# A change to a kernel

A Trainium2 kernel in raw Bass. Each change is traced through the code before it is run; then its result is given, and at the end why.

## The inputs

From the reference program:

~~~python
kernel_name = 'mk_flamingo_gated_d1_seqx_r8_7691e2'
~~~

The reference program's inputs, by name, type and shape:

~~~text
x: float32 [8, 56, 128]
ctx_1024: float32 [8, 1500, 128]
g_xattn: float32 [1]
g_ffn: float32 [1]
L0_xattn_w_q: float32 [128, 128]
L0_xattn_w_k: float32 [128, 128]
L0_xattn_w_v: float32 [128, 128]
L0_xattn_w_o: float32 [128, 128]
L0_ffn_gate_w: float32 [8, 128]
L0_ffn_gate_up_w: float32 [8, 1024, 128]
L0_ffn_down_w: float32 [8, 128, 512]
~~~

## The kernel

This version passes the check below. Parts that the changes do not touch are left out, as marked.

~~~python
from contextlib import ExitStack
import concourse.bass as bass
from concourse import mybir
B, TQ, D = 8, 56, 128
TK = 1500
H, HD = 16, 8
E, F = 8, 512
EPS = 1e-5
SCALE = HD ** -0.5
TOK = B * TQ
NR = 4
RT = TOK // NR
KT = -(-TK // 128)
LAST = TK - 128 * (KT - 1)
KPAD = 128 * KT
NCH = 3
CK = 512
PARTS = [(0, CK), (CK, TK - CK)]
G, GC = 4, 4 * TQ
NP, PC = 8, 2 * TQ
SC = H * TQ
VP = 17
VW = VP * (NP - 1) + 32
HP = NP // 2
MR = 96
KR = MR + 2 * HP
MOVES = 16 * 3
NU = 2 * B
RUN = 6
RUNS = KT // RUN
DEN, LATER, ROWS_BANK = 6, 10, 1
LAST_RUNS = [(0, 4), (4, 9), (9, KT)]
PV_ALL = RUNS * (NU - 1) + len(LAST_RUNS)
FIRST_EXP = 3
FIRST_NORM = 3
UM = NCH * HP
AHEAD = 3
RING = UM + 3
RING0 = UM + AHEAD
TAIL = 10
NB = 3
FT = F // 128
OWN = (NR - 1) * RT
LOGITS_MADE, COMB_MADE = 9, 18
ROWS = 128
def chunk(n):
    return CK * n, min(CK, TK - CK * n)
# ... lines 48 to 53 left out
def flamingo_block(nc, x, ctxT, g_attn, g_ffn, wqT, wkT, wvT, wo, gwT, guT, dnT, out):
    f32, f32r = mybir.dt.float32, mybir.dt.float32r
    ALU, ACT, AX = mybir.AluOpType, mybir.ActivationFunctionType, mybir.AxisListType
    with ExitStack() as stack:
        def sb(name, shape, dt=f32):
            return stack.enter_context(nc.sbuf_tensor(name, shape, dt))
        def pb(name, shape):
            return stack.enter_context(nc.psum_tensor(name, shape, f32))
        def sem(name):
            return stack.enter_context(nc.semaphore(name))
# ... lines 64 to 72 left out
        o_sb = sb("o_sb", [128, 2 * PC])
        o_norm = sb("o_norm", [128, NR, 4, 2, TQ])
        inv_den = sb("inv_den", [128, 2 * PC])
# ... lines 76 to 91 left out
        minus_half = sb("minus_half", [RT, NR])
        gates = sb("gates", [128, 2])
        tanh_g = sb("tanh_g", [128, 2])
        ident = sb("ident", [128, 128])
        head_mask3 = sb("head_mask3", [128, G, 4])
        head_mask = sb("head_mask", [128, 4])
        den_sel = sb("den_sel", [128, 128])
        row_mask = sb("row_mask", [ROWS, NP])
        pair_mask = sb("pair_mask", [2 * HP, HP])
        scratch = sb("scratch", [128, 1])
        expert_now = sb("expert_now", [ROWS, 2, 128], f32r)
        before = sb("before", [RT, E, E])
        logits = sb("logits", [RT, NR, E])
# ... lines 105 to 116 left out
        GATE, UP, DOWN = range(3)
# ... lines 118 to 132 left out
        max_ps = pb("max_ps", [128, 3, 512])
        o_ps = pb("o_ps", [128, 512])
# ... lines 135 to 153 left out
        q_done, q_high_saved, q_low_saved, q_full_saved, q_rest_saved = map(
            sem, ("q_done", "q_high_saved", "q_low_saved", "q_full_saved", "q_rest_saved"))
# ... lines 156 to 158 left out
        blank_ready, ident_ready, rows_ready, heads_ready = map(sem, ("blank_ready", "ident_ready", "rows_ready", "heads_ready"))
        scores_done, exp_done, pv_done = map(sem, ("scores_done", "exp_done", "pv_done"))
        max_done, max_taken = map(sem, ("max_done", "max_taken"))
        nm_step, rows_made = map(sem, ("nm_step", "rows_made"))
        rows_done = sem("rows_done")
        o_saved, o_norm_ready = map(sem, ("o_saved", "o_norm_ready"))
        ln_step, tanh_ready = map(sem, ("ln_step", "tanh_ready"))
        wo_done, x1_ready = map(sem, ("wo_done", "x1_ready"))
        logits_done, logits_exp, router_step, comb_ready = map(sem, ("logits_done", "logits_exp", "router_step", "comb_ready"))
        combT_done, combT_saved = map(sem, ("combT_done", "combT_saved"))
        select_ready, bc_done, xe_full, xe_high, xe_ready, x_split = map(sem, ("select_ready", "bc_done", "xe_full", "xe_high", "xe_ready", "x_split"))
        weights_high, weights_low, zeros_ready = map(sem, ("weights_high", "weights_low", "zeros_ready"))
        gate_done, up_done, gelu_ready, hact_full, hact_high, hact_ready, down_done = map(
# ... lines 172 to 174 left out
        def bc(ap, shape):
            return ap.to_broadcast(shape)
        def nxt(i, par, k):
            return i + (par + k) // 2, (par + k) % 2
        def batch(i, par):
            return 2 * i + par
        def unit(i, par, h):
            return 4 * i + 2 * par + h
        def ring(u, k):
            return RING0 + RING * u + k
        def ahead(i, par, h, k):
            i1, par1 = nxt(i, par, (h + k) // 2)
            return i1, par1, (h + k) % 2
# ... lines 188 to 192 left out
        def weights_of(kind, e):
            return [gu_sb[:, e, 0:F], gu_sb[:, e, F:2 * F], dn_sb[:, e, :, :].rearrange("p j d -> p (j d)")][kind]
        def block_diagonal(eng, b, par, h):
            src = q_parts[:, 2 * h:2 * h + 2, bass.ds(TQ * b, TQ)].bitcast(f32).unsqueeze(2)
            mask = head_mask[0:MR, :].unsqueeze(1).unsqueeze(3)
            return eng.tensor_tensor(qx[0:MR, par, 2 * h:2 * h + 2, :].rearrange("p g (h c) -> p g h c", h=4),
                                     bc(src, [MR, 2, 4, TQ]), bc(mask, [MR, 2, 4, TQ]), ALU.mult)
# ... lines 200 to 207 left out
            def move_unit(par, h):
                for g in range(2):
                    move_keys(sp, par, h, g, (0, TK), kx_loaded[2 * par + h][g])
# ... lines 211 to 242 left out
            def load_expert(e):
                sp.dma_start(gu_sb[:, e, :], guT[:, e, :]).then_inc(ffn_loaded, 16)
                sp.dma_start(dn_sb[:, e, :, :], dnT[:, e, :, :]).then_inc(ffn_loaded, 16)
# ... lines 246 to 256 left out
        def _(pool):
            steps = [0]
            def serial(ins):
                steps[0] += 1
                ins.then_inc(pool_step, 1)
                pool.wait_ge(pool_step, steps[0])
# ... lines 263 to 269 left out
            nc.gpsimd.affine_select(out=row_mask[:, :], in_=row_mask[:, :], compare_op=ALU.not_equal,
                                    fill=1.0, base=-NP, pattern=[[-1, NP]], channel_multiplier=1).then_inc(rows_ready, 1)
            serial(nc.gpsimd.memset(head_mask3[:, :, :], 1.0))
            serial(nc.gpsimd.affine_select(out=head_mask3[:, :, :], in_=head_mask3[:, :, :], compare_op=ALU.is_ge,
# ... lines 274 to 277 left out
            pool.wait_ge(var_ready, 1)
            nc.gpsimd.tensor_tensor(rstd[:, :], var_eps[:, :], minus_half[:, :], ALU.pow).then_inc(rstd_ready, 1)
            def ones_rows(slot):
                nc.gpsimd.memset(kx[MR:128, slot, :, :].bitcast(f32), 1.0).then_inc(kx_ones, 1)
                pool.wait_ge(kx_ones, slot + 1)
            pool.wait_ge(xn_ready, NR)
            ones_rows(0)
            serial(nc.gpsimd.memset(pair_mask[:, :], 0.0))
            for r in (0, HP):
                serial(nc.gpsimd.affine_select(out=pair_mask[:, :], in_=pair_mask[:, :], compare_op=ALU.not_equal,
                                               fill=1.0, base=-r, pattern=[[-1, HP]], channel_multiplier=1))
            serial(nc.gpsimd.memset(den_sel[:, :], 0.0))
            sel = den_sel[:, :].rearrange("k (j m) -> k j m", j=4)
            serial(nc.gpsimd.affine_select(out=sel, in_=sel, compare_op=ALU.not_equal, fill=1.0,
                                           base=-16, pattern=[[-32, 4], [0, 32]], channel_multiplier=1))
            serial(nc.gpsimd.memset(before[:, :, :], 1.0))
            nc.gpsimd.affine_select(out=before[:, :, :], in_=before[:, :, :], compare_op=ALU.is_ge, fill=0.0,
                                    base=-1, pattern=[[1, E], [-1, E]], channel_multiplier=0).then_inc(consts, 1)
            def stage(b, par, h):
                block_diagonal(nc.gpsimd, b, par, h).then_inc(qx_ready, 1)
            def k_rest(b, par, n):
                start, size = chunk(n)
                pool.wait_ge(k_saved, 2 * (NCH * b + n + 1))
                nc.gpsimd.tensor_tensor(k_low[:, par, start:start + size], k_full[:, start:start + size],
                                        k_high[:, par, start:start + size].bitcast(f32), ALU.subtract
                                        ).then_inc(k_low_saved, 1)
            pool.wait_ge(consts, 1)
            for g in (2, 3):
                pool.wait_ge(q_full_saved, g - 1)
                if g == 3:
                    pool.wait_ge(q_rest_saved, 1)
                low = q_parts[64:MR, g, :]
                nc.gpsimd.tensor_tensor(low, q_full[g - 2], low.bitcast(f32), ALU.subtract).then_inc(q_rest_saved, 1)
            pool.wait_ge(mask_ready, 1)
            pool.wait_ge(q_low_saved, 2)
# ... lines 313 to 320 left out
            k_rest(1, 1, 1)
            k_rest(1, 1, 2)
            pool.wait_ge(k_low_saved, 2 * NCH)
            ones_rows(2)
            ones_rows(3)
            serial(nc.gpsimd.memset(combT[:, :].bitcast(f32), 0.0))
            def normalise(i, par, h, turn=RING + DEN):
                u = unit(i, par, h)
                half = "p (s c) -> p s c"
                pool.wait_ge(max_taken, ring(u, turn) + 1)
                nc.gpsimd.tensor_tensor(o_norm[:, i, 2 * h:2 * h + 2, par, :],
                                        o_sb[:, PC * h:PC * h + PC].rearrange(half, s=2),
                                        inv_den[:, PC * h:PC * h + PC].rearrange(half, s=2), ALU.mult
                                        ).then_inc(o_norm_ready, 1)
            def body(i, par):
                b = batch(i, par)
                pool.wait_ge(scores_done, KT * 2 * b + 1)
                stage(b + 1, 1 - par, 1)
                k_rest(b + 2, par, 0)
                pool.wait_ge(scores_done, KT * (2 * b + 1))
                stage(b + 2, par, 0)
                k_rest(b + 2, par, 1)
# ... lines 343 to 356 left out
            def split_weights(kind, e, made):
                nc.gpsimd.tensor_copy(weight_parts[:, kind, e, 0, :], weights_of(kind, e)).then_inc(weights_high, 1)
                weights_rest(kind, e, e, made)
            def select(e, par):
                nc.gpsimd.tensor_copy(expert_now[:, par, :], bc(row_mask[:, e].unsqueeze(1), [ROWS, 128])).then_inc(select_ready, 1)
            pool.wait_ge(ffn_loaded, 16 * (1 + 2 * E))
            pool.wait_ge(scores_done, KT * (NU - 2))
            split_weights(GATE, 0, 1)
            normalise(3, 0, 1)
            pool.wait_ge(nm_step, 3 * NU)
            split_weights(GATE, 1, 2)
            pool.wait_ge(var_ready, 2)
            nc.gpsimd.tensor_tensor(rstd[:, 0:NR - 1], var_eps[:, 0:NR - 1], minus_half[:, 0:NR - 1], ALU.pow
                                    ).then_inc(rstd_ready, 1)
            pool.wait_ge(xn_ready, 2 * NR - 1)
            split_weights(UP, 0, 3)
            split_weights(DOWN, 0, 4)
            normalise(3, 1, 0, TAIL)
            pool.wait_ge(var_ready, 3)
            nc.gpsimd.tensor_tensor(rstd[:, NR - 1:NR], var_eps[:, NR - 1:NR], minus_half[:, NR - 1:NR], ALU.pow
                                    ).then_inc(rstd_ready, 1)
            pool.wait_ge(rows_ready, 1)
            weights_rest(GATE, 2, 0, 5)
            def expert(i, par):
# ... lines 381 to 399 left out
        def _(act):
# ... lines 401 to 405 left out
            def k_copy(b, par, n, bank, whole=True):
                start, size = chunk(n)
                act.wait_ge(k_done, NCH * b + n + 1)
                nc.scalar.activation(k_high[:, par, start:start + size], bank[:, 0:size], ACT.Copy
                                     ).then_inc(k_saved, 1 if whole else 2)
                if whole:
                    nc.scalar.activation(k_full[:, start:start + size], bank[:, 0:size], ACT.Copy).then_inc(k_saved, 1)
            def keys_moved(i, par):
                for h in range(2):
                    for g in range(2):
                        act.wait_ge(kx_loaded[2 * par + h][g], MOVES * (i + 1))
            def v_copy(b, par, n):
                act.wait_ge(v_done, 3 * b + n + 1)
                dst = v_sb[:, par, 4 * n:4 * n + 4, 0:VP * NP].rearrange("k t (p c) -> k t p c", p=NP)[:, :, :, 0:16]
                src = misc_ps[:, :].rearrange("k (t p c) -> k t p c", t=4, p=NP)
                nc.scalar.activation(dst, src, ACT.Copy).then_inc(v_saved, 1)
            def exp_tile(i, par, h, t, banks=None):
                bank = banks[t % len(banks)] if banks else score_ps[:, t % 3, :]
                act.wait_ge(scores_done, KT * unit(i, par, h) + t + 1)
                nc.scalar.activation(probs[:, (KT * h + t) % 8, :], bank[:, 0:SC // 2],
                                     ACT.Exp, scale=SCALE).then_inc(exp_done, 1)
            def o_copy(i, par, h, attended=None):
                u = unit(i, par, h)
                act.wait_ge(o_norm_ready, u + FIRST_NORM - 1)
                act.wait_ge(pv_done, RUNS * (u + 1) if attended is None else attended)
                nc.scalar.activation(o_sb[:, PC * h:PC * h + PC], o_ps[:, PC * h:PC * h + PC], ACT.Copy
                                     ).then_inc(o_saved, 1)
            def q_copy(g):
                act.wait_ge(q_done, g + 1)
                nc.scalar.activation(q_parts[:, g, :], q_banks[g][0:MR, 0:TOK], ACT.Copy).then_inc(q_high_saved, 1)
            k_copy(0, 0, 0, score_ps[:, 0, :], whole=False)
            act.wait_ge(xT_done, 1)
            nc.scalar.activation(xnT[:, :], misc_ps[:, 0:TOK], ACT.Copy).then_inc(xT_saved, 1)
            k_copy(0, 0, 1, score_ps[:, 1, :], whole=False)
# ... lines 440 to 444 left out
            for g in (2, 3):
                nc.scalar.activation(q_full[g - 2], q_banks[g][64:MR, 0:TOK], ACT.Copy).then_inc(q_full_saved, 1)
            act.wait_ge(cleared, 2)
            for n in range(NCH):
                v_copy(0, 0, n)
            act.wait_ge(g_loaded, 32)
            nc.scalar.activation(tanh_g[:, :], gates[:, :], ACT.Tanh).then_inc(tanh_ready, 1)
            act.wait_ge(q_rest_saved, 2)
            for n in range(NCH):
                k_copy(1, 1, n, score_ps[:, n, :])
            v_copy(1, 1, 0)
            def evacuate(i, par, h, c):
                b = batch(i, par)
                if c == 1:
                    v_copy(b + 1, 1 - par, 1 + h)
                elif h == 1 and c == 2:
                    act.wait_ge(pv_done, RUNS * (2 * b + 1) + 1)
                    v_copy(b + 2, par, 0)
                else:
                    if h == 0 and c == 0:
                        keys_moved(i, par)
                        act.wait_ge(k_low_saved, NCH * (b + 2))
                    k_copy(b + 2, par, 2 if h else c // 2, misc_ps)
            def attention(i, par, h, jobs=(evacuate, evacuate, evacuate)):
                for t in range(RUN):
                    exp_tile(i, par, h, t)
                if jobs[0]:
                    jobs[0](i, par, h, 0)
                if jobs[1]:
                    jobs[1](i, par, h, 1)
                for t in range(RUN, KT):
                    exp_tile(i, par, h, t)
                if jobs[2]:
                    jobs[2](i, par, h, 2)
                o_copy(i, par, h)
            def last_values(i, par, h, c):
                v_copy(B - 1, 1, 1 + c)
# ... lines 482 to 490 left out
            o_copy(3, 1, 0)
            for t in range(KT):
                exp_tile(3, 1, 1, t, last_banks)
            act.wait_ge(xT_done, 2)
            nc.scalar.activation(xnT[:, 0:OWN], early_xT_ps[:, 0:OWN], ACT.Copy).then_inc(xT_saved, 1)
            nc.scalar.activation(x_high[:, 0:OWN], early_xT_ps[:, 0:OWN], ACT.Copy).then_inc(xT_saved, 1)
            o_copy(3, 1, 1, PV_ALL)
            def weights_copy(kind, e, par):
                nc.scalar.activation(weight_parts[:, kind, par, 0, :], weights_of(kind, e), ACT.Copy).then_inc(weights_high, 1)
            def gelu(e, par, j, banks=gate_banks):
                act.wait_ge(gate_done, FT * e + j + 1)
                nc.scalar.activation(gelu_sb[:, par, j, :], banks[j % len(banks)][:, 0:TOK], ACT.Gelu).then_inc(gelu_ready, 1)
            act.wait_ge(ffn_loaded, 16 * (1 + 2 * E))
            act.wait_ge(xT_done, 3)
            nc.scalar.activation(xnT[:, OWN:TOK], xT_ps[:, OWN:TOK], ACT.Copy).then_inc(xT_saved, 1)
            nc.scalar.activation(x_high[:, OWN:TOK], xT_ps[:, OWN:TOK], ACT.Copy).then_inc(xT_saved, 1)
            act.wait_ge(router_step, LOGITS_MADE)
            nc.scalar.activation(pr[:, :, :], logits[:, :, :], ACT.Exp).then_inc(logits_exp, 1)
            nc.scalar.activation(scratch[:, :], tanh_g[:, 0:1], ACT.Gelu)
            act.wait_ge(pv_done, PV_ALL)
            for e in range(2):
                for j in range(FT):
                    gelu(e, e, j, first_banks[e])
            weights_copy(GATE, 2, 0)
            act.wait_ge(combT_done, 1)
            nc.scalar.activation(combT[0:2 * E, :], max_ps[0:2 * E, 1, 0:TOK], ACT.Copy).then_inc(combT_saved, 1)
            def expert(i, par, split_down=True, split_gate=True):
                e = batch(i, par)
                def hact_copy(j):
                    act.wait_ge(hact_full, FT * e + j + 1)
                    nc.scalar.activation(hact_parts[:, j, 0, :], hact[:, j, :], ACT.Copy).then_inc(hact_high, 1)
# ... lines 522 to 545 left out
        def _(dve):
            ln = [0]
            def layer_norm(src, turn, first, end, between=None):
                for r in range(first, end):
                    nc.vector.bn_stats(stats[:, r, :], src[:, r, :]).then_inc(ln_step, 1)
                    ln[0] += 1
                dve.wait_ge(ln_step, ln[0])
                for r in range(first, end):
                    nc.vector.bn_aggr(mean_var[:, r, :], stats[:, r, :]).then_inc(ln_step, 1)
                    ln[0] += 1
                dve.wait_ge(ln_step, ln[0])
                nc.vector.tensor_scalar(var_eps[:, first:end], mean_var[:, first:end, 1], EPS, None, ALU.add
                                        ).then_inc(var_ready, 1)
                if between:
                    between()
                dve.wait_ge(rstd_ready, turn)
                for r in range(first, end):
                    nc.vector.tensor_scalar(xn[:, r, :], src[:, r, :], mean_var[:, r, 0:1], rstd[:, r:r + 1],
                                            ALU.subtract, ALU.mult).then_inc(xn_ready, 1)
            def attended(turn, first, end, between=None):
                for r in range(first, end):
                    dve.wait_ge(wo_done, r + 1)
                    nc.vector.scalar_tensor_tensor(x1[:, r, :], token_banks[r][0:RT, :], tanh_g[0:RT, 0:1],
                                                   x_sb[:, r, :], ALU.mult, ALU.add).then_inc(x1_ready, 1)
                dve.wait_ge(x1_ready, end)
                layer_norm(x1, turn, first, end, between)
            def k_rest(b, n, bank):
                start, size = chunk(n)
                dve.wait_ge(k_saved, 2 * (NCH * b + n + 1))
                nc.vector.tensor_tensor(k_low[:, 0, start:start + size], bank[:, 0:size],
                                        k_high[:, 0, start:start + size].bitcast(f32), ALU.subtract
                                        ).then_inc(k_low_saved, 1)
            def take_max(turn, bank, n, first=False, turns=1):
                p, c = max_product(n, first)
                size = chunk(c)[1]
                dve.wait_ge(max_done, turn + 1)
                nc.vector.reduce_max(part_max[:, p, c:c + 1], max_ps[0:PC, bank, 0:size],
                                     AX.X).then_inc(max_taken, turns)
            def negate_max(v, taken):
                dve.wait_ge(max_taken, taken)
                nc.vector.tensor_reduce(neg_max[:, :], part_max[:, :, :], AX.X, ALU.max, negate=True).then_inc(nm_step, 1)
                dve.wait_ge(nm_step, 3 * v + 1)
                nc.vector.tensor_copy(neg_max_parts[:, 0, :], neg_max[:, :]).then_inc(nm_step, 1)
                dve.wait_ge(nm_step, 3 * v + 2)
                nc.vector.tensor_tensor(neg_max_parts[:, 1, :], neg_max[:, :], neg_max_parts[:, 0, :].bitcast(f32),
                                        ALU.subtract).then_inc(nm_step, 1)
                dve.wait_ge(nm_step, 3 * v + 3)
            def max_rows(v, bank, par, h):
                dve.wait_ge(rows_done, v + 1)
                dst = qx[MR:KR, par, 2 * h:2 * h + 2, :].rearrange("r g (p c) -> r (g p) c", p=2)
                full = [2 * HP, HP, PC]
                nc.vector.tensor_tensor(dst, bc(max_ps[0:2 * HP, bank, 0:PC].unsqueeze(1), full),
                                        bc(pair_mask[:, :].unsqueeze(2), full), ALU.mult).then_inc(rows_made, 1)
            def invert(u, h, turn, bank):
                dve.wait_ge(o_norm_ready, u + FIRST_NORM - 1)
                dve.wait_ge(max_done, turn + 1)
                nc.vector.reciprocal(inv_den[:, PC * h:PC * h + PC], max_ps[:, bank, 0:PC]).then_inc(max_taken, 1)
            nc.vector.memset(blank, 0.0).then_inc(blank_ready, 1)
            nc.vector.memset(scratch[:, :], 0.0).then_inc(scratch_ready, 1)
            nc.vector.memset(ctx_sb[:, 0, TK:KPAD], 0.0).then_inc(o_norm_ready, 1)
            nc.vector.memset(ctx_sb[:, 1, TK:KPAD], 0.0).then_inc(o_norm_ready, FIRST_NORM - 1)
            nc.vector.memset(o_sb[:, PC:2 * PC], 1.0).then_inc(o_saved, 1)
            values = v_sb[:, :, :, 0:VP * NP].rearrange("k a t (p c) -> k (a t) p c", p=NP)
            nc.vector.memset(values[:, :, :, VP - 1:VP], 1.0).then_inc(cleared, 1)
            nc.vector.memset(v_sb[:, :, :, VP * NP:VW], 1.0).then_inc(cleared, 1)
            dve.wait_ge(x_loaded, 16)
            def add_masks():
                dve.wait_ge(heads_ready, 1)
                nc.vector.tensor_reduce(head_mask[:, :], head_mask3[:, :, :].rearrange("p g h -> p h g"), AX.X,
                                        ALU.add).then_inc(mask_ready, 1)
# ... lines 616 to 625 left out
            k_rest(0, 2, score_ps[:, 2, :])
            dve.wait_ge(mask_ready, 1)
            dve.wait_ge(q_low_saved, 2)
            block_diagonal(nc.vector, 0, 0, 0).then_inc(qx_ready, 1)
            for n in range(UM):
                take_max(n, n % 3, n, first=True)
            negate_max(0, UM)
            take_max(UM, 0, 0)
            max_rows(0, 2, 0, 0)
            take_max(UM + 1, 1, 1)
            take_max(UM + 2, 2, 2)
            def attention(i, par, h):
                u = unit(i, par, h)
                for n in range(RUN):
                    take_max(ring(u, n), n % 3, AHEAD + n)
                invert(u - 1, 1 - h, ring(u, DEN), DEN % 3)
                for n in range(RUN + AHEAD, UM):
                    take_max(ring(u, n - 2), (n - 2) % 3, n)
                negate_max(u + 1, ring(u, LATER))
                for n in range(AHEAD):
                    take_max(ring(u, LATER + n), (LATER + n) % 3, n, turns=3 if n == AHEAD - 1 else 1)
                max_rows(u + 1, ROWS_BANK, *ahead(i, par, h, 1)[1:])
            def last_but_one(u):
                for n in range(DEN):
                    take_max(ring(u, n), n % 3, AHEAD + n)
                invert(u - 1, 1, ring(u, DEN), DEN % 3)
                for n in range(DEN + 1, TAIL):
                    take_max(ring(u, n), n % 3, AHEAD + n - 1)
                negate_max(u + 1, ring(u, TAIL))
                max_rows(u + 1, ROWS_BANK, 1, 1)
            with dve.Fori(0, B // 2 - 1) as i:
                attention(i, 0, 0)
                attention(i, 0, 1)
                attention(i, 1, 0)
                attention(i, 1, 1)
            attention(3, 0, 0)
            attention(3, 0, 1)
            last_but_one(NU - 2)
            dve.wait_ge(tanh_ready, 1)
            attended(2, 0, NR - 1, lambda: invert(NU - 2, 0, ring(NU - 2, TAIL), 0))
            nc.vector.memset(zeros.bitcast(f32), 0.0).then_inc(zeros_ready, 1)
            def x_rest(first, end, saved):
                dve.wait_ge(xT_saved, saved)
                nc.vector.tensor_tensor(x_low[:, first:end], xnT[:, first:end], x_high[:, first:end].bitcast(f32),
                                        ALU.subtract).then_inc(x_split, 1)
            x_rest(0, OWN, 3)
            invert(NU - 1, 1, ring(NU - 2, TAIL + 1), 1)
            dve.wait_ge(max_taken, ring(NU - 2, TAIL + 1) + 1)
            nc.vector.tensor_tensor(o_norm[:, NR - 1, 2:4, 1, :], o_sb[:, PC:2 * PC].rearrange("p (s c) -> p s c", s=2),
                                    inv_den[:, PC:2 * PC].rearrange("p (s c) -> p s c", s=2), ALU.mult
                                    ).then_inc(o_norm_ready, 1)
            steps = [0]
            def serial(ins):
                steps[0] += 1
                ins.then_inc(router_step, 1)
                dve.wait_ge(router_step, steps[0])
# ... lines 682 to 714 left out
            def x_expert_full(e, par):
                dve.wait_ge(bc_done, e + 1)
                nc.vector.tensor_tensor(x_expert, max_ps[:, par, 0:TOK], xnT[:, :], ALU.mult).then_inc(xe_full, 1)
            def x_expert_copy(e, par):
                dve.wait_ge(xe_full, e + 1)
                nc.vector.tensor_copy(x_expert_high[:, par, :], x_expert).then_inc(xe_high, 1)
            def x_expert_rest(e, par):
                dve.wait_ge(xe_high, e + 1)
                nc.vector.tensor_tensor(x_expert_low[:, par, :], x_expert, x_expert_high[:, par, :].bitcast(f32),
                                        ALU.subtract).then_inc(xe_ready, 1)
# ... lines 725 to 735 left out
                def rest(j):
                    dve.wait_ge(hact_high, FT * e + j + 1)
                    nc.vector.tensor_tensor(hact_parts[:, j, 1, :], hact[:, j, :],
                                            hact_parts[:, j, 0, :].bitcast(f32), ALU.subtract).then_inc(hact_ready, 1)
# ... lines 740 to 753 left out
            def late_product(e, j):
                dve.wait_ge(up_done, FT * e + j + 1)
                nc.vector.tensor_tensor(hact_late[e % 2][:, j, :], up_banks[j % NB][:, 0:TOK], gelu_sb[:, e % 2, j, :],
                                        ALU.mult).then_inc(hact_full, 1)
# ... lines 758 to 773 left out
        def _(pe):
            def k_project(b, par, n, bank):
                start, size = chunk(n)
                nc.tensor.matmul(bank[:, 0:size], wk_sb[:, :], ctx_sb[:, par, start:start + size],
                                 start=True, stop=True).then_inc(k_done, 1)
# ... lines 779 to 784 left out
            def begin(i, par, h):
                pe.wait_ge(rows_made, unit(i, par, h) + 1)
                if par == 0 and h == 1:
                    pe.wait_ge(kx_ones, 4)
            def scores(i, par, h, t, banks=None):
                m = 128 if t < KT - 1 else LAST
                bank = banks[t % len(banks)] if banks else score_ps[:, t % 3, :]
                if banks is None or t < 3:
                    pe.wait_ge(exp_done, KT * unit(i, par, h) + t + FIRST_EXP - 2)
                elif t >= len(banks):
                    pe.wait_ge(exp_done, KT * unit(i, par, h) + t + FIRST_EXP - len(banks) + 1)
                for g in range(2):
                    last = nc.tensor.matmul(bank[0:m, GC * g:GC * g + GC],
                                            kx[0:KR, 2 * par + h, g, 128 * t:128 * t + m],
                                            qx[0:KR, par, 2 * h + g, :], start=True, stop=True)
                last.then_inc(scores_done, 1)
            def next_bank(turn):
                pe.wait_ge(max_taken, turn - 2)
            def max_scores(i, par, h, n, turn, bank, first=False, turns=1):
                v, slot = unit(i, par, h), 2 * par + h
                p, c = max_product(n, first)
                start, size = chunk(c)
                if n == 0:
                    pe.wait_ge(qx_ready, v + 1)
                if not first and n % 6 == 0:
                    pe.wait_ge(kx_loaded[slot][n // 6], MOVES * (i + 1))
                if not first or n >= 3:
                    next_bank(turn)
                nc.tensor.matmul(max_ps[0:PC, bank, 0:size], qx[0:MR, par, 2 * h + p // 2, PC * (p % 2):PC * (p % 2) + PC],
                                 kx[0:MR, slot, p // 2, start:start + size], start=True, stop=True
                                 ).then_inc(max_done, turns)
            def attend(i, par, h, q, runs=None):
                u = unit(i, par, h)
                first, end = runs[q] if runs else (RUN * q, RUN * q + RUN)
                if q == 0 and h == 0:
                    pe.wait_ge(v_saved, NCH * (batch(i, par) + 1))
                if not runs:
                    pe.wait_ge(exp_done, KT * u + end + FIRST_EXP)
                for t in range(first, end):
                    if runs:
                        pe.wait_ge(exp_done, KT * u + t + 1 + FIRST_EXP)
                    m = 128 if t < KT - 1 else LAST
                    for j in range(HP):
                        p = HP * h + j
                        last = nc.tensor.matmul(o_ps[32 * j:32 * j + 32, PC * h:PC * h + PC],
                                                v_sb[0:m, par, t, VP * p:VP * p + 32],
                                                probs[0:m, (KT * h + t) % 8, PC * j:PC * j + PC],
                                                start=(t == 0), stop=(t == KT - 1), skip_group_check=True)
                last.then_inc(pv_done, 1)
            def transpose_max(v, turn, bank):
                pe.wait_ge(nm_step, 3 * (v + 1))
                next_bank(turn)
                nc.tensor.matmul(max_ps[0:2 * HP, bank, 0:PC],
                                 neg_max_parts[:, :, :].bitcast(f32).rearrange("t a p -> t (a p)"),
                                 ident[0:PC, 0:PC], start=True, stop=True).then_inc(rows_done, 1)
            def denominators(u, h, turn, bank):
                pe.wait_ge(o_saved, u + 2)
                next_bank(turn)
                nc.tensor.matmul(max_ps[:, bank, 0:PC], den_sel[:, :], o_sb[:, PC * h:PC * h + PC], start=True, stop=True
                                 ).then_inc(max_done, 1)
            def project(i, par, h, c):
                b = batch(i, par)
                if h == 0 and c == 0:
                    pe.wait_ge(ctx_loaded[par], 16 * (i + 2))
                    pe.wait_ge(v_saved, NCH * (b + 1) + 1)
                    k_project(b + 2, par, 0, misc_ps)
                elif c == 1:
                    pe.wait_ge(k_saved, 2 * (NCH * (b + 2) + 1 + 2 * h))
                    v_project(1 - par, 1 + h)
                elif h == 0:
                    pe.wait_ge(v_saved, NCH * (b + 1) + 2)
                    k_project(b + 2, par, 1, misc_ps)
                elif c == 0:
                    pe.wait_ge(k_saved, 2 * (NCH * (b + 2) + 2))
                    k_project(b + 2, par, 2, misc_ps)
                else:
                    pe.wait_ge(v_saved, NCH * (b + 2))
                    v_project(par, 0)
            def last_values(i, par, h, c):
                if c < 2:
                    pe.wait_ge(v_saved, NCH * (B - 1) + 1 + c)
                    v_project(1, 1 + c)
# ... lines 867 to 882 left out
            def q_project(g):
                nc.tensor.matmul(q_banks[g][0:MR, 0:TOK], wq_sb[:, g, :], xnT[:, :], start=True, stop=True
                                 ).then_inc(q_done, 1)
# ... lines 886 to 920 left out
            def attention(i, par, h, job=project):
                u = unit(i, par, h)
                u1, u2 = ahead(i, par, h, 1), ahead(i, par, h, 2)
                for t in range(RUN - 1):
                    max_scores(*u1, AHEAD + t, ring(u, t), t % 3)
                    if t == 0:
                        begin(i, par, h)
                    scores(i, par, h, t)
                scores(i, par, h, RUN - 1)
                max_scores(*u1, AHEAD + RUN - 1, ring(u, RUN - 1), (RUN - 1) % 3)
                job(i, par, h, 0)
                denominators(u - 1, 1 - h, ring(u, DEN), DEN % 3)
                attend(i, par, h, 0)
                job(i, par, h, 1)
                for n in range(RUN + AHEAD, UM):
                    max_scores(*u1, n, ring(u, n - 2), (n - 2) % 3)
                    scores(i, par, h, n - AHEAD)
                for n in range(AHEAD - 1):
                    max_scores(*u2, n, ring(u, LATER + n), (LATER + n) % 3)
                    scores(i, par, h, KT - AHEAD + n)
                scores(i, par, h, KT - 1)
                max_scores(*u2, AHEAD - 1, ring(u, LATER + AHEAD - 1), (LATER + AHEAD - 1) % 3, turns=3)
                job(i, par, h, 2)
                transpose_max(u + 1, ring(u, LATER + AHEAD), ROWS_BANK)
                attend(i, par, h, 1)
            def project_out(r, normalised):
# ... lines 947 to 951 left out
            def project_row(i, par, h, c):
                project_out(c, FIRST_NORM + 4 * (c + 1))
            def transpose_tokens(first, end, ready, bank=xT_ps):
                for r in range(first, end):
                    pe.wait_ge(xn_ready, ready + r + 1)
                    last = nc.tensor.matmul(bank[:, RT * r:RT * r + RT], xn[:, r, :], ident[0:RT, 0:RT],
                                            start=True, stop=True)
                last.then_inc(xT_done, 1)
# ... lines 960 to 966 left out
            attention(3, 0, 1, project_row)
            def last_scores(h, first, end):
                for t in range(first, end):
                    if t == 0:
                        begin(3, 1, h)
                    scores(3, 1, h, t, last_banks if h else None)
            def last_max(n, turn):
                max_scores(3, 1, 1, n, ring(NU - 2, turn), turn % 3)
            def keep_warm(times, bank=o_ps):
                for _ in range(times):
                    nc.tensor.matmul(bank[:, 0:128], den_sel[:, :], den_sel[:, :], start=True, stop=True)
            for t in range(RUN):
                last_max(AHEAD + t, t)
                last_scores(0, t, t + 1)
            denominators(NU - 3, 1, ring(NU - 2, RUN), RUN % 3)
            for t in range(RUN, 8):
                last_max(AHEAD + t, t + 1)
                last_scores(0, t, t + 1)
            last_max(UM - 1, TAIL - 1)
            attend(3, 1, 0, 0)
            last_scores(0, 8, 11)
            transpose_max(NU - 1, ring(NU - 2, TAIL), ROWS_BANK)
            last_scores(0, 11, KT)
            attend(3, 1, 0, 1)
            last_scores(1, 0, 5)
            denominators(NU - 2, 0, ring(NU - 2, TAIL), 0)
            last_scores(1, 5, 8)
            attend(3, 1, 1, 0, LAST_RUNS)
            last_scores(1, 8, KT)
            pe.wait_ge(exp_done, KT * (NU - 1) + 8 + FIRST_EXP)
            transpose_tokens(0, NR - 1, NR, early_xT_ps)
            attend(3, 1, 1, 1, LAST_RUNS)
            attend(3, 1, 1, 2, LAST_RUNS)
            denominators(NU - 1, 1, ring(NU - 2, TAIL + 1), 1)
            def route(first, end):
                for r in range(first, end):
                    nc.tensor.matmul(max_ps[0:RT, 2, E * r:E * r + E], xnT[:, RT * r:RT * r + RT], gw_sb[:, :],
                                     start=True, stop=True).then_inc(logits_done, 1)
            keep_warm(2)
            pe.wait_ge(xT_saved, 2)
            pe.wait_ge(ffn_loaded, 16 * (1 + 2 * E))
            pe.wait_ge(max_taken, ring(NU - 2, TAIL) + 1)
            route(0, NR - 1)
            def product3(out, w_high, w_low, high, low, start=True, stop=True):
                nc.tensor.matmul(out, w_high, high, start=start, stop=False, skip_group_check=True)
                nc.tensor.matmul(out, w_high, low, start=False, stop=False, skip_group_check=True)
                return nc.tensor.matmul(out, w_low, high, start=False, stop=stop, skip_group_check=True)
            def parts(kind, par, j):
                return [weight_parts[:, kind, par, s, 128 * j:128 * j + 128] for s in range(2)]
            def gate(par, j, banks=gate_banks):
                product3(banks[j % len(banks)][:, 0:TOK], *parts(GATE, par, j), x_high, x_low).then_inc(gate_done, 1)
            def gate_part(par, j, first, end):
                return product3(first_banks[par][j][:, first:end], *parts(GATE, par, j), x_high[:, first:end], x_low[:, first:end])
# ... lines 1020 to 1068 left out
                def next_gate(j):
                    pe.wait_ge(gelu_ready, FT * (e + 2) + j - 1)
                    gate(par, j)
# ... lines 1072 to 1093 left out
            def late_down(e, j):
                pe.wait_ge(hact_full, FT * e + j + 1)
                nc.tensor.matmul(o_ps[:, 0:TOK], dn_sb[:, e, j, :], hact_late[e % 2][:, j, :], start=False,
                                 stop=e == E - 1 and j == FT - 1, skip_group_check=True).then_inc(down_done, 1)
# ... lines 1098 to 1110 left out
def kernel(x, ctx_1024, g_xattn, g_ffn, L0_xattn_w_q, L0_xattn_w_k, L0_xattn_w_v, L0_xattn_w_o,
# ... lines 1112 to 1124 left out
    arrays = {
# ... lines 1126 to 1129 left out
        "wqT": layout(np.tile(np.asarray(L0_xattn_w_q).T.reshape(D, G, 1, 32), (1, 1, 3, 1)).reshape(D, G, MR)),
# ... lines 1131 to 1139 left out
    args = [nc.dram_tensor(f"in_{n}", a.shape, f32, kind="ExternalInput").ap() for n, a in arrays.items()]
    result = nc.dram_tensor("out_0", (RT, NR, D), f32, kind="ExternalOutput").ap()
# ... lines 1142 to 1145 left out
~~~

## The check

Each version is built for the chip and then run in the instruction-level simulator with its race detector on. The run must end, and the outputs must be finite and agree with the reference within bounds. A version can fail by a data race, a semaphore race, a deadlock, NaN or inf, wrong values, a read of memory that it has not written, or a refusal by the build. The simulator fills memory that was never written with NaN and refuses most reads of bytes that still belong to an earlier tile.

## Change 1, to the kernel above

~~~diff
--- before.py
+++ after.py
@@ -28,9 +28,10 @@
 NU = 2 * B
 RUN = 6
 RUNS = KT // RUN
-DEN, LATER, ROWS_BANK = 6, 10, 1
+MID, SEVENTH, LATER, ROWS_BANK = 4, 6, 10, 1
+DEN_ROW = 16
 LAST_RUNS = [(0, 4), (4, 9), (9, KT)]
-PV_ALL = RUNS * (NU - 1) + len(LAST_RUNS)
+PV_ALL = RUNS * NU + len(LAST_RUNS)
 FIRST_EXP = 3
 FIRST_NORM = 3
 UM = NCH * HP
@@ -95,7 +96,6 @@
         ident = sb("ident", [128, 128])
         head_mask3 = sb("head_mask3", [128, G, 4])
         head_mask = sb("head_mask", [128, 4])
-        den_sel = sb("den_sel", [128, 128])
         row_mask = sb("row_mask", [ROWS, NP])
         pair_mask = sb("pair_mask", [2 * HP, HP])
         scratch = sb("scratch", [128, 1])
@@ -162,6 +162,7 @@
         nm_step, rows_made = map(sem, ("nm_step", "rows_made"))
         rows_done = sem("rows_done")
         o_saved, o_norm_ready = map(sem, ("o_saved", "o_norm_ready"))
+        den_taken, inv_ready = map(sem, ("den_taken", "inv_ready"))
         ln_step, tanh_ready = map(sem, ("ln_step", "tanh_ready"))
         wo_done, x1_ready = map(sem, ("wo_done", "x1_ready"))
         logits_done, logits_exp, router_step, comb_ready = map(sem, ("logits_done", "logits_exp", "router_step", "comb_ready"))
@@ -286,10 +287,6 @@
             for r in (0, HP):
                 serial(nc.gpsimd.affine_select(out=pair_mask[:, :], in_=pair_mask[:, :], compare_op=ALU.not_equal,
                                                fill=1.0, base=-r, pattern=[[-1, HP]], channel_multiplier=1))
-            serial(nc.gpsimd.memset(den_sel[:, :], 0.0))
-            sel = den_sel[:, :].rearrange("k (j m) -> k j m", j=4)
-            serial(nc.gpsimd.affine_select(out=sel, in_=sel, compare_op=ALU.not_equal, fill=1.0,
-                                           base=-16, pattern=[[-32, 4], [0, 32]], channel_multiplier=1))
             serial(nc.gpsimd.memset(before[:, :, :], 1.0))
             nc.gpsimd.affine_select(out=before[:, :, :], in_=before[:, :, :], compare_op=ALU.is_ge, fill=0.0,
                                     base=-1, pattern=[[1, E], [-1, E]], channel_multiplier=0).then_inc(consts, 1)
@@ -324,10 +321,11 @@
             ones_rows(2)
             ones_rows(3)
             serial(nc.gpsimd.memset(combT[:, :].bitcast(f32), 0.0))
-            def normalise(i, par, h, turn=RING + DEN):
+            def normalise(i, par, h):
                 u = unit(i, par, h)
                 half = "p (s c) -> p s c"
-                pool.wait_ge(max_taken, ring(u, turn) + 1)
+                pool.wait_ge(o_saved, u + 2)
+                pool.wait_ge(inv_ready, u + 2)
                 nc.gpsimd.tensor_tensor(o_norm[:, i, 2 * h:2 * h + 2, par, :],
                                         o_sb[:, PC * h:PC * h + PC].rearrange(half, s=2),
                                         inv_den[:, PC * h:PC * h + PC].rearrange(half, s=2), ALU.mult
@@ -371,7 +369,7 @@
             pool.wait_ge(xn_ready, 2 * NR - 1)
             split_weights(UP, 0, 3)
             split_weights(DOWN, 0, 4)
-            normalise(3, 1, 0, TAIL)
+            normalise(3, 1, 0)
             pool.wait_ge(var_ready, 3)
             nc.gpsimd.tensor_tensor(rstd[:, NR - 1:NR], var_eps[:, NR - 1:NR], minus_half[:, NR - 1:NR], ALU.pow
                                     ).then_inc(rstd_ready, 1)
@@ -427,7 +425,7 @@
             def o_copy(i, par, h, attended=None):
                 u = unit(i, par, h)
                 act.wait_ge(o_norm_ready, u + FIRST_NORM - 1)
-                act.wait_ge(pv_done, RUNS * (u + 1) if attended is None else attended)
+                act.wait_ge(pv_done, RUNS * (u + 2) if attended is None else attended)
                 nc.scalar.activation(o_sb[:, PC * h:PC * h + PC], o_ps[:, PC * h:PC * h + PC], ACT.Copy
                                      ).then_inc(o_saved, 1)
             def q_copy(g):
@@ -458,7 +456,7 @@
                 if c == 1:
                     v_copy(b + 1, 1 - par, 1 + h)
                 elif h == 1 and c == 2:
-                    act.wait_ge(pv_done, RUNS * (2 * b + 1) + 1)
+                    act.wait_ge(pv_done, RUNS * (2 * b + 2) + 1)
                     v_copy(b + 2, par, 0)
                 else:
                     if h == 0 and c == 0:
@@ -562,11 +560,13 @@
                 for r in range(first, end):
                     nc.vector.tensor_scalar(xn[:, r, :], src[:, r, :], mean_var[:, r, 0:1], rstd[:, r:r + 1],
                                             ALU.subtract, ALU.mult).then_inc(xn_ready, 1)
-            def attended(turn, first, end, between=None):
+            def attended(turn, first, end, between=None, summed=None):
                 for r in range(first, end):
                     dve.wait_ge(wo_done, r + 1)
                     nc.vector.scalar_tensor_tensor(x1[:, r, :], token_banks[r][0:RT, :], tanh_g[0:RT, 0:1],
                                                    x_sb[:, r, :], ALU.mult, ALU.add).then_inc(x1_ready, 1)
+                if summed:
+                    summed()
                 dve.wait_ge(x1_ready, end)
                 layer_norm(x1, turn, first, end, between)
             def k_rest(b, n, bank):
@@ -596,10 +596,13 @@
                 full = [2 * HP, HP, PC]
                 nc.vector.tensor_tensor(dst, bc(max_ps[0:2 * HP, bank, 0:PC].unsqueeze(1), full),
                                         bc(pair_mask[:, :].unsqueeze(2), full), ALU.mult).then_inc(rows_made, 1)
-            def invert(u, h, turn, bank):
+            def reciprocals(u, h, done=None):
                 dve.wait_ge(o_norm_ready, u + FIRST_NORM - 1)
-                dve.wait_ge(max_done, turn + 1)
-                nc.vector.reciprocal(inv_den[:, PC * h:PC * h + PC], max_ps[:, bank, 0:PC]).then_inc(max_taken, 1)
+                dve.wait_ge(pv_done, RUNS * (u + 2) if done is None else done)
+                nc.vector.reciprocal(inv_den[:, PC * h:PC * h + PC], o_ps[:, PC * h:PC * h + PC]).then_inc(den_taken, 1)
+            def spread_inverse(u, h):
+                half = inv_den[:, PC * h:PC * h + PC]
+                nc.vector.stream_shuffle(half, half, [DEN_ROW] * 32).then_inc(inv_ready, 1)
             nc.vector.memset(blank, 0.0).then_inc(blank_ready, 1)
             nc.vector.memset(scratch[:, :], 0.0).then_inc(scratch_ready, 1)
             nc.vector.memset(ctx_sb[:, 0, TK:KPAD], 0.0).then_inc(o_norm_ready, 1)
@@ -629,6 +632,9 @@
             block_diagonal(nc.vector, 0, 0, 0).then_inc(qx_ready, 1)
             for n in range(UM):
                 take_max(n, n % 3, n, first=True)
+                if n == 7:
+                    dve.wait_ge(q_full_saved, 1)
+                    nc.vector.memset(o_ps[:, PC:2 * PC], 1.0).then_inc(pv_done, RUNS)
             negate_max(0, UM)
             take_max(UM, 0, 0)
             max_rows(0, 2, 0, 0)
@@ -636,20 +642,29 @@
             take_max(UM + 2, 2, 2)
             def attention(i, par, h):
                 u = unit(i, par, h)
-                for n in range(RUN):
+                for n in range(MID):
                     take_max(ring(u, n), n % 3, AHEAD + n)
-                invert(u - 1, 1 - h, ring(u, DEN), DEN % 3)
-                for n in range(RUN + AHEAD, UM):
+                reciprocals(u - 1, 1 - h)
+                for n in range(MID, RUN):
+                    take_max(ring(u, n), n % 3, AHEAD + n)
+                dve.wait_ge(den_taken, u + 1)
+                take_max(ring(u, SEVENTH), SEVENTH % 3, AHEAD + RUN, turns=2)
+                spread_inverse(u - 1, 1 - h)
+                for n in range(AHEAD + RUN + 1, UM):
                     take_max(ring(u, n - 2), (n - 2) % 3, n)
                 negate_max(u + 1, ring(u, LATER))
                 for n in range(AHEAD):
                     take_max(ring(u, LATER + n), (LATER + n) % 3, n, turns=3 if n == AHEAD - 1 else 1)
                 max_rows(u + 1, ROWS_BANK, *ahead(i, par, h, 1)[1:])
             def last_but_one(u):
-                for n in range(DEN):
+                for n in range(MID):
                     take_max(ring(u, n), n % 3, AHEAD + n)
-                invert(u - 1, 1, ring(u, DEN), DEN % 3)
-                for n in range(DEN + 1, TAIL):
+                reciprocals(u - 1, 1)
+                dve.wait_ge(den_taken, u + 1)
+                for n in range(MID, RUN):
+                    take_max(ring(u, n), n % 3, AHEAD + n, turns=2 if n == RUN - 1 else 1)
+                spread_inverse(u - 1, 1)
+                for n in range(RUN + 1, TAIL):
                     take_max(ring(u, n), n % 3, AHEAD + n - 1)
                 negate_max(u + 1, ring(u, TAIL))
                 max_rows(u + 1, ROWS_BANK, 1, 1)
@@ -662,15 +677,18 @@
             attention(3, 0, 1)
             last_but_one(NU - 2)
             dve.wait_ge(tanh_ready, 1)
-            attended(2, 0, NR - 1, lambda: invert(NU - 2, 0, ring(NU - 2, TAIL), 0))
+            attended(2, 0, NR - 1, lambda: spread_inverse(NU - 2, 0), lambda: reciprocals(NU - 2, 0))
             nc.vector.memset(zeros.bitcast(f32), 0.0).then_inc(zeros_ready, 1)
             def x_rest(first, end, saved):
                 dve.wait_ge(xT_saved, saved)
                 nc.vector.tensor_tensor(x_low[:, first:end], xnT[:, first:end], x_high[:, first:end].bitcast(f32),
                                         ALU.subtract).then_inc(x_split, 1)
             x_rest(0, OWN, 3)
-            invert(NU - 1, 1, ring(NU - 2, TAIL + 1), 1)
-            dve.wait_ge(max_taken, ring(NU - 2, TAIL + 1) + 1)
+            reciprocals(NU - 1, 1, PV_ALL)
+            dve.wait_ge(den_taken, NU + 1)
+            spread_inverse(NU - 1, 1)
+            dve.wait_ge(o_saved, NU + 1)
+            dve.wait_ge(inv_ready, NU + 1)
             nc.vector.tensor_tensor(o_norm[:, NR - 1, 2:4, 1, :], o_sb[:, PC:2 * PC].rearrange("p (s c) -> p s c", s=2),
                                     inv_den[:, PC:2 * PC].rearrange("p (s c) -> p s c", s=2), ALU.mult
                                     ).then_inc(o_norm_ready, 1)
@@ -816,6 +834,9 @@
             def attend(i, par, h, q, runs=None):
                 u = unit(i, par, h)
                 first, end = runs[q] if runs else (RUN * q, RUN * q + RUN)
+                if q == 0:
+                    pe.wait_ge(o_saved, u + 1)
+                    pe.wait_ge(den_taken, u + 1)
                 if q == 0 and h == 0:
                     pe.wait_ge(v_saved, NCH * (batch(i, par) + 1))
                 if not runs:
@@ -837,11 +858,6 @@
                 nc.tensor.matmul(max_ps[0:2 * HP, bank, 0:PC],
                                  neg_max_parts[:, :, :].bitcast(f32).rearrange("t a p -> t (a p)"),
                                  ident[0:PC, 0:PC], start=True, stop=True).then_inc(rows_done, 1)
-            def denominators(u, h, turn, bank):
-                pe.wait_ge(o_saved, u + 2)
-                next_bank(turn)
-                nc.tensor.matmul(max_ps[:, bank, 0:PC], den_sel[:, :], o_sb[:, PC * h:PC * h + PC], start=True, stop=True
-                                 ).then_inc(max_done, 1)
             def project(i, par, h, c):
                 b = batch(i, par)
                 if h == 0 and c == 0:
@@ -929,15 +945,16 @@
                 scores(i, par, h, RUN - 1)
                 max_scores(*u1, AHEAD + RUN - 1, ring(u, RUN - 1), (RUN - 1) % 3)
                 job(i, par, h, 0)
-                denominators(u - 1, 1 - h, ring(u, DEN), DEN % 3)
+                max_scores(*u1, AHEAD + RUN, ring(u, SEVENTH), SEVENTH % 3, turns=2)
                 attend(i, par, h, 0)
                 job(i, par, h, 1)
-                for n in range(RUN + AHEAD, UM):
+                for n in range(AHEAD + RUN + 1, UM):
                     max_scores(*u1, n, ring(u, n - 2), (n - 2) % 3)
-                    scores(i, par, h, n - AHEAD)
+                    scores(i, par, h, n - AHEAD - 1)
                 for n in range(AHEAD - 1):
                     max_scores(*u2, n, ring(u, LATER + n), (LATER + n) % 3)
-                    scores(i, par, h, KT - AHEAD + n)
+                    scores(i, par, h, KT - AHEAD - 1 + n)
+                scores(i, par, h, KT - 2)
                 scores(i, par, h, KT - 1)
                 max_scores(*u2, AHEAD - 1, ring(u, LATER + AHEAD - 1), (LATER + AHEAD - 1) % 3, turns=3)
                 job(i, par, h, 2)
@@ -970,15 +987,14 @@
                     if t == 0:
                         begin(3, 1, h)
                     scores(3, 1, h, t, last_banks if h else None)
-            def last_max(n, turn):
-                max_scores(3, 1, 1, n, ring(NU - 2, turn), turn % 3)
-            def keep_warm(times, bank=o_ps):
+            def last_max(n, turn, turns=1):
+                max_scores(3, 1, 1, n, ring(NU - 2, turn), turn % 3, turns=turns)
+            def keep_warm(times, bank):
                 for _ in range(times):
-                    nc.tensor.matmul(bank[:, 0:128], den_sel[:, :], den_sel[:, :], start=True, stop=True)
+                    nc.tensor.matmul(bank[:, 0:128], ident[:, :], ident[:, :], start=True, stop=True)
             for t in range(RUN):
-                last_max(AHEAD + t, t)
+                last_max(AHEAD + t, t, 2 if t == RUN - 1 else 1)
                 last_scores(0, t, t + 1)
-            denominators(NU - 3, 1, ring(NU - 2, RUN), RUN % 3)
             for t in range(RUN, 8):
                 last_max(AHEAD + t, t + 1)
                 last_scores(0, t, t + 1)
@@ -988,24 +1004,21 @@
             transpose_max(NU - 1, ring(NU - 2, TAIL), ROWS_BANK)
             last_scores(0, 11, KT)
             attend(3, 1, 0, 1)
-            last_scores(1, 0, 5)
-            denominators(NU - 2, 0, ring(NU - 2, TAIL), 0)
-            last_scores(1, 5, 8)
+            last_scores(1, 0, 8)
             attend(3, 1, 1, 0, LAST_RUNS)
             last_scores(1, 8, KT)
             pe.wait_ge(exp_done, KT * (NU - 1) + 8 + FIRST_EXP)
             transpose_tokens(0, NR - 1, NR, early_xT_ps)
             attend(3, 1, 1, 1, LAST_RUNS)
             attend(3, 1, 1, 2, LAST_RUNS)
-            denominators(NU - 1, 1, ring(NU - 2, TAIL + 1), 1)
             def route(first, end):
                 for r in range(first, end):
                     nc.tensor.matmul(max_ps[0:RT, 2, E * r:E * r + E], xnT[:, RT * r:RT * r + RT], gw_sb[:, :],
                                      start=True, stop=True).then_inc(logits_done, 1)
-            keep_warm(2)
+            keep_warm(2, max_ps[:, 0, :])
             pe.wait_ge(xT_saved, 2)
             pe.wait_ge(ffn_loaded, 16 * (1 + 2 * E))
-            pe.wait_ge(max_taken, ring(NU - 2, TAIL) + 1)
+            pe.wait_ge(max_taken, ring(NU - 2, TAIL))
             route(0, NR - 1)
             def product3(out, w_high, w_low, high, low, start=True, stop=True):
                 nc.tensor.matmul(out, w_high, high, start=start, stop=False, skip_group_check=True)
~~~

### Trace

1. The hunks in order.
- Constants: `DEN` becomes `MID=4`, `SEVENTH=6`, `DEN_ROW=16`; `PV_ALL = 2*16+3 = 35`, was 33.
- `den_sel` (SBUF) and its Pool setup go; semaphores `den_taken` and `inv_ready` arrive.
- Pool `normalise` waits on `o_saved` and `inv_ready` instead of `max_taken`.
- ACT: two `pv_done` counts rise by 2.
- DVE: `attended` gains `summed`; `invert` becomes `reciprocals` (reads `o_ps`) and `spread_inverse` (a shuffle inside `inv_den`). A memset of `o_ps[:, 112:224]` adds `RUNS=2` to `pv_done`. The takes are renumbered.
- PE: `attend` gains two waits, `denominators` goes, score order shifts, `keep_warm` moves to `max_ps` bank 0 with `ident`, and the wait of `route` drops by 1.

2. Data meaning. `attend` writes 32 rows per j from `VP * p:VP * p + 32`. Row 16 is the ones column, hence the denominator; rows 17..31 hold the next pair's values. For p=7 the columns are 119..150, with 136..150 set to 1.0 by the `cleared` memset. Every row of `o_ps` read by `reciprocal` is therefore written. `[DEN_ROW] * 32` copies row 16 over each group of 32, replacing the meaningless reciprocals. An exactly zero weighted sum could give inf. Old `den_sel` picked rows 16, 48, 80, 112: the same rows.

3. `pv_done`. The memset makes 2 and each unit adds 2. `reciprocals(-1, 1)` in unit 0 waits for 2*1=2, met by the memset. `attend(0)` waits `den_taken >= 1`, which follows that reciprocal, so PE cannot increment before the memset's count is used; the two incrementing engines are ordered. `o_copy` of unit 0 waits for 4, unit 13 for 30 = 2+28, unit 14 for 32. Unit 15 uses 35 = 32+3. The `v_copy` wait 2*(2b+2)+1 = 4b+5 is the old 4b+3 plus 2. The counts agree.

4. Does the memset hit `o_ps` while in use? It waits `q_full_saved >= 1`, the ACT read of `q_banks[2]`. The definition of `q_banks` is left out, so whether that bank is `o_ps` is not shown. PE's first attend writes come after `den_taken`. Nothing printed contradicts the wait.

5. Ring of `max_done`/`max_taken`, base r = ring(u,0). PE issues turns 0..5, then turn 6 (n=9) with `turns=2`, then n=10 and 11 as turns 8 and 9, then 10, 11 and 12 with 3. The sum is 6+2+2+2+3 = 15 = `RING`. DVE takes the same series with the same amounts. Turn 6, bank 0, needs r+4, so turn 3 has been read. Turn 8, bank 2, needs r+6, so turn 5 has been read. Turn 9, bank 0, needs r+7, and only the double count of turn 6 passes it. Turn 10, bank 1, needs r+8; bank 1 was last used in turn 4. `negate_max` waits r+10 = 6+2+2. All close.

6. Last-but-one unit. PE: t=5 has two turns (7 total), then turns 7, 8, 9 make 10. DVE: n=5 with two, then 7..9, also 10 = `TAIL`. Turn 7 (bank 1) needs r+5, turn 4 read. Turn 8 (bank 2) needs r+6, met after turn 5. Turn 9 (bank 0) needs r+7, and turn 3 was read earlier. `transpose_max` in bank 1 needs r+8, turn 7 read. `route` waits r+10, exactly the final count; the old +1 belonged to the removed product.

7. Score order. New PE order: 0..5, attend tiles 0..5, then 6, 7 (n-4 for n=10, 11), 8, 9, 10, 11, then attend 6..11. All 12 tiles appear. The `probs` ring has 8 slots: tile 8 overwrites tile 0, attended before score 8; the next unit's tile 0 overwrites tile 4. Safe by PE program order.

8. PE writes against readers of `o_ps`. `attend(u,0)` waits `o_saved >= u+1` (`o_copy` of u-1; the count starts at 1) and `den_taken >= u+1` (reciprocal of u-1). For u=14 both need 15, from unit 13; for u=15 both need 16, from unit 14. So neither reader of the other half overlaps a PE write in that bank.

9. Do those waits deadlock? In unit u, DVE takes turns 0..3 before the reciprocal, and PE has issued turns 0..6 before `attend`; turn 6 needs only r+4. `reciprocals(u-1)` waits `o_norm_ready >= u+1`, the normalise of u-3, which `o_copy(u-1)` needs too and which previously gated the removed product ahead of attend. At u=15, `reciprocals(14)` follows three `x1` rows; their `wo_done` comes from `project_row` in unit 13, and `pv_done` 32 from `attend(3,1,0,1)`. No cycle appears. Pool's exact body lines are left out.

10. Is `inv_den` ordered? In the loop `den_taken >= u+1` stands before the shuffle. In the `attended(2, ...)` path no such wait is printed: the reciprocal is followed by bn_stats, `ln_step` waits, bn_aggr, another wait, then the shuffle. The `ln_step` counts come only from later DVE instructions. The Trainium skill calls the VectorE queue strict FIFO and says a next op does not start until the pipe empties, and that a semaphore or an intervening op removes the stale read; both are present here. The reader `normalise` waits `inv_ready >= u+2`, and reuse of a half waits for that normalise through `o_norm_ready`.

11. ACT and DVE read the same half of `o_ps`: `o_copy(u)` and `reciprocals(u)` both wait `pv_done >= 2(u+2)` and nothing orders the two. The bytes are only read, so no value can change by ordering. The Trainium skill states that on silicon even read with read of one bank and quadrant raises a collision. Whether the simulator's detector counts two reads is not shown; a race needing a write does not exist here. This remains open as the largest risk.

12. Tail. `keep_warm(2, max_ps[:, 0, :])` follows `transpose_max`, which waited `nm_step >= 3*NU`, after every take of bank 0. The old code wrote denominators there between `last_scores(1, 0, 5)` and `(1, 5, 8)`, which suggests bank 0 is no bank of `last_banks`. `ident` is ready from earlier transposes. Could a later PE write reach `o_ps` before `o_copy(15)`? The removed product carried `o_saved >= 17`; the later gate bank lists are left out. DVE's final `o_norm` waits `o_saved` 17 and `inv_ready` 17, so work hanging on it is ordered.

13. Legality: `reciprocal` takes one PSUM input and writes SBUF; the memset writes fp32 to PSUM; the shuffle runs SBUF to SBUF within 32-partition groups. All suit VectorE. SBUF shrinks.

14. Weighing: counts, rings, slots and orders close. The riskiest new access is the DVE read of `o_ps`, protected from PE by `pe.wait_ge(den_taken, u + 1)`; left over are the simultaneous ACT read and the unseen bank lists. The forecast is a pass, with a PSUM bank conflict as the likeliest failure.

Verdict before the run: it passes the check (chance of passing: 69 in 100).

### Result

The version failed with a data race.

~~~text
PsumBankConflict: PSUM bank conflict (core 0): DVE READ(o_ps) and the earlier Activation READ(o_ps) both use PSUM bank 6, partitions 0-31, and nothing orders them: the earlier instruction is Activation instruction #43 and engine DVE is only synchronized with Activation instructions through #40.
Prior Instruction I-775 : ACT Activation wait:S[pv_done]>=R[Activation_tmp_772] out=[dt.float32@o_sb_set:[[224, 128], [1, 112]]] in=[dt.float32@o_ps_set:[[512, 128], [1, 112]], 0, 1, 0] func=ActivationFunctionType.Copy  update:S[o_saved]++1
Current Instruction I-1520 : DVE Reciprocal wait:S[pv_done]>=R[DVE_tmp_1517] out=[dt.float32@inv_den_set:[[224, 128], [1, 112]]] in=[dt.float32@o_ps_set:[[512, 128], [1, 112]]]  update:S[den_taken]++1
~~~

## Trying a fix

Step 11 found this: the current I-1520 is the reciprocal of `reciprocals`, the prior I-775 the copy of `o_copy`; both read bank 6 after `pv_done`. DVE has synchronized only through Activation #40, and the copy is #43. `reciprocals` must wait for `o_saved >= u + 2`, mending every call.

~~~diff
--- before.py
+++ after.py
@@ -600,4 +600,5 @@
                 dve.wait_ge(o_norm_ready, u + FIRST_NORM - 1)
                 dve.wait_ge(pv_done, RUNS * (u + 2) if done is None else done)
+                dve.wait_ge(o_saved, u + 2)
                 nc.vector.reciprocal(inv_den[:, PC * h:PC * h + PC], o_ps[:, PC * h:PC * h + PC]).then_inc(den_taken, 1)
             def spread_inverse(u, h):
~~~

The initial memset supplies count 1 for unit -1, and each copy adds 1, so every reciprocal follows its own copy. The next copy follows the next PE run, which waits on `den_taken`. The new risk is a deadlock, but `o_copy(u - 1)` needs no DVE work of unit u after its fourth take. A hidden tail bank conflict remains possible, since the removed product also held PE on `o_saved`. Chance of passing: 80 in 100.

The patched version passed the check.

The run confirms that `dve.wait_ge(o_saved, u + 2)` clears the reported conflict and adds no deadlock; the patched version was not run on a chip. The patch cures the fault in every call of `reciprocals`, unit 15 included. It puts the copy before the reciprocal of the same half, an overlap that the bank rule forbids anyway, and makes the later `dve.wait_ge(o_saved, NU + 1)` redundant. The tail conflict that the forecast left possible did not appear.

## Why change 1 failed

The deciding rule is in the PSUM page of the Trainium skill: a ScalarE read and a VectorE read of one bank and quadrant at the same time collide, with no write involved. The run completes with status 1004 and the readers mostly get wrong data, so a chip would be harmed whenever the two reads overlap.

Before the change only ACT read the attention result in `o_ps`. PE waited on `o_saved` in `denominators`, and DVE read the product from `max_ps`.

The trace in hindsight. Step 11 found the exact pair and the missing order and kept it open as the largest risk, but played it down: "The bytes are only read, so no value can change by ordering". That contradicts the skill rule cited in the same step, since colliding readers mostly get wrong data on the chip. "A race needing a write does not exist here" is true only of such a race and settles nothing: the collision rule needs no write. Two waits on one `pv_done` count, read with that rule, were enough to forecast a failure.

Step 14 names "a PSUM bank conflict as the likeliest failure" yet forecasts a pass. Step 8 is sound but covers only PE against the readers.

The recounts in steps 3, 5 and 6 hold: 35, 15 and 10. Step 9 says that PE has issued turns 0..6 before `attend`, which is not so in unit 14: there PE issues turns 0 to 5 and 7 to 9 first. Turns 7 to 9 need takes that DVE makes after `reciprocals(13, 1)`, and that reciprocal needs nothing of the `attend` calls of unit 14, so this order closes no cycle either. Step 10 accepted the shuffle in the `attended` path without a `den_taken` wait; the patched version leaves that path so and passes.

To carry over. When a change gives a PSUM bank a second reading engine, look for a wait that orders the two readers: ScalarE and VectorE reads of one bank and quadrant conflict with no write involved, and two waits on the same producer count release both together.
